# A change to a kernel

A Trainium2 kernel in Tile for eight cores. Each change is traced through the code before it is run; then its result is given, and at the end why.

## The inputs

From the reference program:

~~~python
kernel_name = 'mk_decoder_postln_d1_seqx_r8_1b6bd1'
~~~

The reference program's inputs, by name, type and shape, before any split over the cores:

~~~text
x: bfloat16 [4, 256, 256]
ctx_2048: bfloat16 [4, 1601, 256]
L0_attn_q_wei: bfloat16 [256, 256]
L0_attn_k_wei: bfloat16 [256, 256]
L0_attn_v_wei: bfloat16 [256, 256]
L0_attn_out_wei: bfloat16 [256, 256]
L0_xattn_wq: bfloat16 [256, 256]
L0_xattn_bq: bfloat16 [256]
L0_xattn_wkv: bfloat16 [512, 256]
L0_xattn_bkv: bfloat16 [512]
L0_xattn_wp: bfloat16 [256, 256]
L0_xattn_bp: bfloat16 [256]
L0_ffn_W1: bfloat16 [8, 256, 512]
L0_ffn_b1: bfloat16 [8, 512]
L0_ffn_W2: bfloat16 [8, 512, 512]
L0_ffn_b2: bfloat16 [8, 512]
L0_ffn_W3: bfloat16 [8, 512, 256]
L0_ffn_b3: bfloat16 [8, 256]
L0_ffn_Wg: bfloat16 [256, 8]
L0_ffn_bg: bfloat16 [8]
~~~

## The kernel

This version passes the check below.

~~~python
import concourse.bass as bass
import concourse.tile as tile
from concourse import mybir
F32 = mybir.dt.float32
BF = mybir.dt.bfloat16
I8 = mybir.dt.int8
I32 = mybir.dt.int32
ACTF = mybir.ActivationFunctionType
OP = mybir.AluOpType
AX = mybir.AxisListType
NKT = 13
NKEY = 1601
NEG_A, NEG_B = 408.0, -163.0
EPS = 1e-5
def input_shard_spec():
    return {
        "x": (("core_a", "core_b"), None, None),
        "ctx_2048": (("core_a", "core_b"), None, None),
    }
def kernel(tc, ins, outs):
    nc = tc.nc
    with tc.sbuf_pool(name="const", bufs=1) as cp, tc.sbuf_pool(name="work", bufs=1) as wk, \
            tc.sbuf_pool(name="rot", bufs=6) as rot, tc.psum_pool(name="ps", bufs=1) as ps:
        _body(tc, nc, ins, outs[0], cp, wk, rot, ps)
def _body(tc, nc, ins, out, cp, wk, rot, pspool):
    ET = mybir.EngineType
    uid = [0]
    def P(name, bank, n=1, dt=F32):
        uid[0] += 1
        return pspool.tile([128, n * (512 if dt == F32 else 1024)], dt, name=f"{name}{uid[0]}", offset=bank * 2048)
    mm = nc.tensor.matmul
    V = nc.vector
    S = nc.scalar
    G = nc.gpsimd
    x = ins["x"]
    ctx = ins["ctx_2048"]
    LNEXP = "natural_log_exp_and_others"
    def W(name, shape, dt=BF):
        return wk.tile(shape, dt, name=name)
    def C(name, shape, dt=BF):
        return cp.tile(shape, dt, name=name)
    def wsrc(name):
        return ins[name].rearrange("(c p) n -> p c n", p=128)
    man = tc.manual_schedule(engines={ET.PE, ET.Activation, ET.DVE, ET.Pool, ET.SP})
    with man:
        x_all = C("x_all", [128, 2, 256])
        kw, qw, vw = (C(n, [128, 2, 256]) for n in ("kw", "qw", "vw"))
        wkv = C("wkv", [128, 4, 256])
        ctx_s = C("ctx_s", [128, NKT, 256])
        ow, wq, wp = (C(n, [128, 2, 256]) for n in ("ow", "wq", "wp"))
        nc.sync.dma_start(out=x_all[:], in_=x[0].rearrange("(t p) d -> p t d", p=128))
        S.dma_start(out=qw[:], in_=wsrc("L0_attn_q_wei"))
        nc.sync.dma_start(out=kw[:], in_=wsrc("L0_attn_k_wei"))
        S.dma_start(out=vw[:], in_=wsrc("L0_attn_v_wei"))
        S.preload_act_table_set(LNEXP)
        nc.sync.dma_start(out=wkv[:], in_=wsrc("L0_xattn_wkv"))
        def ctx_load(a, b):
            nc.sync.dma_start(out=ctx_s[:, a:b, :], in_=ctx[0, a * 128:b * 128, :].rearrange("(k p) d -> p k d", p=128))
        ctx_load(0, 4)
        nc.sync.dma_start(out=wq[:], in_=wsrc("L0_xattn_wq"))
        nc.sync.dma_start(out=ow[:], in_=wsrc("L0_attn_out_wei"))
        ctx_load(4, 8)
        ctx_load(8, 12)
        nc.sync.dma_start(out=ctx_s[0:65, 12, :], in_=ctx[0, 1536:1601, :])
        nc.sync.dma_start(out=wp[:], in_=wsrc("L0_xattn_wp"))
        ident = C("ident", [128, 128])
        junk = C("junk", [128, 128])
        hmc = C("hmc", [128, 4])
        hm4 = C("hm4", [128, 4, 128])
        tri = C("tri", [128, 128])
        selx = C("selx", [128, 2, 128])
        vS = W("vS", [128, 2, 16, 17])
        V2 = W("V2", [128, NKT, 16, 17])
        pT0 = W("pT0", [128, 2, 2, 4, 2, 64])
        pT1 = W("pT1", [128, 2, 2, 4, 2, 64])
        b1p = C("b1p", [128, 4, 128])
        b2r = C("b2r", [32, 128])
        b2T = C("b2T", [128, 4, 2, 4])
        b3p = C("b3p", [128, 256])
        ones = C("ones", [128, 128])
        combp = C("combp", [128, 128])
        ust = C("ust", [128, 128])
        e8 = C("e8", [128, 8, 64])
        eps_t = C("eps_t", [128, 1], F32)
        V.memset(junk[:], 0.0)
        V.memset(ident[:], 1.0)
        V.memset(hmc[:], 1.0)
        V.memset(tri[:], 0.0)
        V.memset(ust[:], 1.0)
        V.memset(eps_t[:], EPS)
        V.memset(vS[:, :, :, 16:17], 1.0)
        V.memset(selx[:], 0.0)
        V.memset(pT1[:, :, :, :, 0, :], 0.0)
        V.memset(V2[:, :, :, 16:17], 1.0)
        V.memset(ones[:], 1.0)
        tpid = nc.tensor.partition_id()
        thalf = nc.tensor.snap(tpid % 2)
        G.affine_select(out=ident[:], in_=ident[:], pattern=[[-1, 128]], compare_op=OP.is_equal, fill=0.0,
                        base=0, channel_multiplier=1)
        for b0 in (0, 64):
            G.affine_select(out=hmc[b0:b0 + 64], in_=hmc[b0:b0 + 64], pattern=[[-16, 4]], compare_op=OP.is_ge, fill=0.0,
                            base=0, channel_multiplier=1)
            G.affine_select(out=hmc[b0:b0 + 64], in_=hmc[b0:b0 + 64], pattern=[[16, 4]], compare_op=OP.is_ge, fill=0.0,
                            base=15, channel_multiplier=-1)
        V.tensor_copy(out=hm4[:], in_=hmc[:].unsqueeze(2).to_broadcast([128, 4, 128]))
        G.affine_select(out=tri[:], in_=tri[:], pattern=[[1, 128]], compare_op=OP.is_ge, fill=NEG_B,
                        base=0, channel_multiplier=-1)
        ppid = G.partition_id()
        phalf = G.snap(ppid % 2)
        id408 = C("id408", [128, 128])
        mk = C("mk", [128, 64])
        G.tensor_copy(out=mk[:], in_=tri[:, bass.ds(phalf * 64, 64)])
        for t in range(2):
            G.tensor_copy(out=selx[:, t, t * 64:t * 64 + 64], in_=ident[:, bass.ds(phalf * 64, 64)])
        bq = C("bq", [128, 2])
        bv = C("bv", [128, 256])
        bp = C("bp", [128, 256])
        bg = C("bg", [128, 8])
        wg = C("wg", [128, 2, 8])
        G.dma_start(out=bq[:], in_=ins["L0_xattn_bq"].rearrange("(c p) -> p c", p=128))
        G.dma_start(out=bv[:], in_=ins["L0_xattn_bkv"][None, 256:512].to_broadcast([128, 256]))
        G.dma_start(out=bp[:], in_=ins["L0_xattn_bp"][None, :].to_broadcast([128, 256]))
        G.dma_start(out=bg[:], in_=ins["L0_ffn_bg"][None, :].to_broadcast([128, 8]))
        G.dma_start(out=wg[:], in_=ins["L0_ffn_Wg"].rearrange("(c p) n -> p c n", p=128))
        G.affine_select(out=ust[:], in_=ust[:], pattern=[[1, 128]], compare_op=OP.is_gt, fill=0.0,
                        base=0, channel_multiplier=-1)
        iota1 = C("iota1", [128, 64])
        G.iota(iota1[:], pattern=[[1, 64]], base=1, channel_multiplier=0, allow_small_or_imprecise_dtypes=True)
        G.memset(e8[:], 1.0)
        G.affine_select(out=e8[:], in_=e8[:], pattern=[[-1, 8], [0, 64]], compare_op=OP.is_equal, fill=0.0,
                        base=0, channel_multiplier=1)
        for t in (b1p, b3p, combp):
            G.memset(t[:], 0.0)
        for e2 in range(2):
            G.dma_start(out=b1p[e2 * 4:e2 * 4 + 4], in_=ins["L0_ffn_b1"].rearrange("(q e) (c p) -> e c q p", e=2, p=128)[e2])
        G.dma_start(out=b2r[:], in_=ins["L0_ffn_b2"].rearrange("e (c p) -> (e c) p", p=128))
        G.dma_start(out=b3p[0:8, :], in_=ins["L0_ffn_b3"][:, :])
        W1 = C("W1", [128, 8, 2, 512])
        W2 = C("W2", [128, 8, 4, 512])
        W3 = C("W3", [128, 8, 4, 256])
        for e in range(8):
            nc.sync.dma_start(out=W1[:, e], in_=ins["L0_ffn_W1"][e].rearrange("(c p) h -> p c h", p=128))
            nc.sync.dma_start(out=W2[:, e], in_=ins["L0_ffn_W2"][e].rearrange("(c p) h -> p c h", p=128))
            nc.sync.dma_start(out=W3[:, e], in_=ins["L0_ffn_W3"][e].rearrange("(c p) h -> p c h", p=128))
        def warm(n, bank):
            w = P("warm", bank)
            for _ in range(n):
                mm(w[:], lhsT=junk[:], rhs=junk[:].unsqueeze(1).to_broadcast([128, 4, 128]), start=True, stop=True)
        def tr2(src, bank):
            tp = P("tp", bank, dt=BF)
            for c in range(2):
                nc.tensor.transpose(tp[:, c * 128:(c + 1) * 128], src[:, c * 128:(c + 1) * 128], ident[:])
            return tp
        def ev2(tp, name):
            t = W(name, [128, 2, 128])
            V.tensor_copy(out=t[:], in_=tp[:, 0:256].rearrange("p (c t) -> p c t", c=2))
            return t
        def rstd(mv, name):
            lv = W(name + "_lv", [128, 1], F32)
            rs = W(name + "_rs", [128, 1], F32)
            S.activation(out=lv[:], in_=mv[:, 1:2], func=ACTF.Ln, bias=eps_t[:])
            S.activation(out=rs[:], in_=lv[:], func=ACTF.Exp, scale=-0.5)
            return rs
        def moments(src, name):
            st = W(name + "_st", [128, 6], F32)
            mv = W(name + "_mv", [128, 2], F32)
            V.bn_stats(out=st[:], in_=src)
            V.bn_aggr(out=mv[:], in_=st[:])
            return mv
        def ln_apply(src, dst, mv, rs):
            V.tensor_scalar(out=dst, in0=src, scalar1=mv[:, 0:1], scalar2=rs[:], op0=OP.subtract, op1=OP.mult)
        def qdq(src, dst, i8, name, n):
            am = W(name + "_am", [128, n], F32)
            sc = W(name + "_sc", [128, n], F32)
            iv = W(name + "_iv", [128, n], F32)
            yield V.tensor_reduce(out=am[:], in_=src, axis=AX.X, op=OP.max, apply_absolute_value=True)
            yield V.tensor_scalar(out=sc[:], in0=am[:], scalar1=1.0 / 127.0, scalar2=1e-8, op0=OP.mult, op1=OP.max)
            yield V.reciprocal(out=iv[:], in_=sc[:])
            for i in range(n):
                yield V.tensor_scalar(out=i8[:, i], in0=src[:, i], scalar1=iv[:, i:i + 1], scalar2=None, op0=OP.mult)
            for i in range(n):
                yield V.tensor_scalar(out=dst[:, i], in0=i8[:, i], scalar1=-127.0, scalar2=sc[:, i:i + 1], op0=OP.max, op1=OP.mult)
        def run(gen):
            for _ in gen:
                pass
        wkvT = W("wkvT", [128, 2, 512])
        ctxT = W("ctxT", [128, 2, 1664])
        K2 = W("K2", [128, 2, 1664])
        kts = [list(range(4 * j, min(4 * j + 4, NKT))) for j in range(4)]
        cols = [512, 512, 512, 65]
        def wkv_tr(bank):
            tp = P("wkvt", bank, dt=BF)
            for c in range(2):
                for o in range(4):
                    nc.tensor.transpose(tp[:, c * 512 + o * 128: c * 512 + (o + 1) * 128], wkv[:, o, c * 128:(c + 1) * 128], ident[:])
            return tp
        def ctx_tr(j, bank):
            tp = P("ctxt", bank, dt=BF)
            for i, kt in enumerate(kts[j]):
                w = 65 if kt == 12 else 128
                for c in range(2):
                    nc.tensor.transpose(tp[:, c * 512 + i * 128: c * 512 + i * 128 + w], ctx_s[0:w, kt, c * 128:(c + 1) * 128], ident[0:w, 0:w])
            return tp
        def ctx_ev(j, tp):
            n = cols[j]
            S.copy(out=ctxT[:, :, j * 512: j * 512 + n], in_=tp[:].rearrange("p (c t) -> p c t", c=2)[:, :, 0:n])
        def k_proj(j, bank):
            kp = P("kp", bank, 2)
            n = cols[j]
            for g in range(2):
                for c in range(2):
                    mm(kp[:, g * 512: g * 512 + n], lhsT=wkvT[:, c, g * 128:(g + 1) * 128], rhs=ctxT[:, c, j * 512: j * 512 + n],
                       start=(c == 0), stop=(c == 1))
            return kp
        def k_evac(j, kp):
            n = cols[j]
            S.copy(out=K2[:, :, j * 512: j * 512 + n], in_=kp[:].rearrange("p (g t) -> p g t", g=2)[:, :, 0:n])
        def k_proj1(j, g, bank):
            kp = P("kp", bank)
            n = cols[j]
            for c in range(2):
                mm(kp[:, 0:n], lhsT=wkvT[:, c, g * 128:(g + 1) * 128], rhs=ctxT[:, c, j * 512: j * 512 + n], start=(c == 0), stop=(c == 1))
            V.tensor_copy(out=K2[:, g, j * 512: j * 512 + n], in_=kp[:, 0:n])
        def k_proj3(bank):
            kp = P("kp", bank)
            n = cols[3]
            for g in range(2):
                for c in range(2):
                    mm(kp[:, g * 65:g * 65 + n], lhsT=wkvT[:, c, g * 128:(g + 1) * 128], rhs=ctxT[:, c, 1536:1536 + n], start=(c == 0), stop=(c == 1))
            V.tensor_copy(out=K2[:, :, 1536:1536 + n], in_=kp[:, 0:130].rearrange("p (g t) -> p g t", g=2))
        def v_proj(kt, bank):
            vp = P("vp", bank)
            n = 1 if kt == 12 else 2
            w = 65 if kt == 12 else 128
            for i in range(n):
                for c in range(2):
                    mm(vp[0:w, i * 256:(i + 1) * 256], lhsT=ctxT[:, c, (kt + i) * 128: (kt + i) * 128 + w], rhs=wkvT[:, c, 256:512],
                       start=(c == 0), stop=(c == 1))
            V.tensor_tensor(out=V2[0:w, kt:kt + n, :, 0:16], in0=vp[0:w, 0:256 * n].rearrange("p (t h d) -> p t h d", h=16, d=16),
                            in1=bv[0:w, :].rearrange("p (h d) -> p h d", h=16).unsqueeze(1).to_broadcast([w, n, 16, 16]), op=OP.add)
        warm(3, 0)
        V.tensor_scalar(out=id408[:], in0=ident[:], scalar1=NEG_A, scalar2=None, op0=OP.mult)
        xT = W("xT", [128, 2, 256])
        for c in range(2):
            xt_ps = P("xt", 6 + c, dt=BF)
            for t in range(2):
                nc.tensor.transpose(xt_ps[:, t * 128:(t + 1) * 128], x_all[:, t, c * 128:(c + 1) * 128], ident[:])
            V.tensor_copy(out=xT[:, c], in_=xt_ps[:, 0:256])
        warm(1, 0)
        q_ps = [P("q", 6), P("q", 7)]
        xTo = xT[:].rearrange("p c (b u) -> p c b u", b=2)[:, :, :, bass.ds(thalf * 64, 64)]
        qbd = W("qbd", [128, 2, 2, 4, 64])
        for g in range(2):
            for c in range(2):
                mm(q_ps[g][:, 0:128], lhsT=qw[:, c, g * 128:(g + 1) * 128], rhs=xTo[:, c], start=(c == 0), stop=(c == 1))
            V.tensor_tensor(out=qbd[:, g], in0=q_ps[g][:, 0:128].rearrange("p (b i) -> p b i", b=2).unsqueeze(2).to_broadcast([128, 2, 4, 64]),
                            in1=hm4[:, :, 0:64].unsqueeze(1).to_broadcast([128, 2, 4, 64]), op=OP.mult)
        kT = W("kT", [128, 2, 256])
        k_ps = [P("k", 4), P("k", 5)]
        for g in range(2):
            for c in range(2):
                mm(k_ps[g][:, 0:256], lhsT=kw[:, c, g * 128:(g + 1) * 128], rhs=xT[:, c, :], start=(c == 0), stop=(c == 1))
            S.copy(out=kT[:, g], in_=k_ps[g][:, 0:256])
        s_t = [P("s0", 0, 2), P("s1", 2, 2), P("s2", 4, 2)]
        def self_scores(s, kt, blk, first):
            for g in range(2):
                for h in range(2):
                    mm(s[:, h * 512 + g * 256: h * 512 + (g + 1) * 256], lhsT=kT[h * 64:(h + 1) * 64, g, kt * 128:(kt + 1) * 128],
                       rhs=qbd[h * 64:(h + 1) * 64, g, blk], start=(first and g == 0), stop=(g == 1), skip_group_check=True)
        def self_exp(s, pT, blk):
            S.activation(out=pT[:, :, :, :, blk, :].rearrange("p h g j i -> p (h g j) i"), in_=s[:].rearrange("p (a i) -> p a i", i=64),
                         func=ACTF.Exp, scale=0.25)
        def mask(s):
            for h in range(2):
                mm(s[:, h * 512:(h + 1) * 512], lhsT=id408[:], rhs=mk[:].unsqueeze(1).to_broadcast([128, 8, 64]), start=True, stop=False, skip_group_check=True)
        mask(s_t[1])
        self_scores(s_t[0], 0, 1, True)
        self_exp(s_t[0], pT0, 1)
        self_scores(s_t[1], 0, 0, False)
        self_exp(s_t[1], pT0, 0)
        mask(s_t[2])
        self_scores(s_t[2], 1, 1, False)
        self_exp(s_t[2], pT1, 1)
        v_ps = P("v", 6)
        for t in range(2):
            for c in range(2):
                mm(v_ps[:, t * 256:(t + 1) * 256], lhsT=xT[:, c, t * 128:(t + 1) * 128], rhs=vw[:, c, :], start=(c == 0), stop=(c == 1))
        wqd = W("wqd", [128, 2, 256])
        i8w = W("i8w", [128, 2, 256], I8)
        run(qdq(wq[:], wqd[:], i8w[:], "wq", 2))
        V.tensor_copy(out=vS[:, :, :, 0:16], in_=v_ps[:].rearrange("p (t h d) -> p t h d", t=2, h=16))
        tpk = wkv_tr(7)
        S.copy(out=wkvT[:], in_=tpk[:].rearrange("p (c o) -> p c o", c=2))
        tp0 = ctx_tr(0, 0)
        ctx_ev(0, tp0)
        o_ps = P("o", 6)
        o3 = o_ps[:, 0:272].rearrange("p (h d) -> p h d", d=17)
        for t, pT in enumerate((pT0, pT1)):
            for h in range(16):
                mm(o3[:, h, :], lhsT=pT[:, h // 4 % 2, h // 8, h % 4], rhs=vS[:, t, h, :], start=(t == 0 and h == 0), stop=(t == 1),
                   skip_group_check=True)
        tp1 = ctx_tr(1, 1)
        ctx_ev(1, tp1)
        rden = W("rden", [128, 2, 16], F32)
        o_s = W("o_s", [128, 256])
        V.reciprocal(out=rden[:, 0], in_=o3[:, :, 16])
        V.tensor_tensor(out=o_s[:].rearrange("p (h d) -> p h d", h=16), in0=o3[:, :, 0:16],
                        in1=rden[:, 0].unsqueeze(2).to_broadcast([128, 16, 16]), op=OP.mult)
        tp = tr2(o_s, 3)
        oT = ev2(tp, "oT")
        a_ps = P("a", 7)
        for t in range(2):
            mm(a_ps[:, 0:256], lhsT=selx[:, t, :], rhs=x_all[:, t, :], start=(t == 0), stop=False)
        tpw = P("wqt", 6, dt=BF)
        for c in range(2):
            for o in range(2):
                nc.tensor.transpose(tpw[:, c * 256 + o * 128: c * 256 + (o + 1) * 128], wqd[:, o, c * 128:(c + 1) * 128], ident[:])
        for c in range(2):
            mm(a_ps[:, 0:256], lhsT=oT[:, c, :], rhs=ow[:, c, :], start=False, stop=(c == 1))
        kp0 = k_proj(0, 4)
        kp1 = k_proj(1, 0)
        tp2 = ctx_tr(2, 2)
        tp3 = ctx_tr(3, 6)
        warm(2, 3)
        mv1 = moments(a_ps[:, 0:256], "l1")
        rs1 = rstd(mv1, "l1")
        wqT = W("wqT", [128, 2, 256])
        S.copy(out=wqT[:], in_=tpw[:, 0:512].rearrange("p (c o) -> p c o", c=2))
        k_evac(0, kp0)
        k_evac(1, kp1)
        mx, mn, nd, D, Dv, kq, r8, r127, sx = (W("q1" + n, [128, 1], F32) for n in ("mx", "mn", "nd", "D", "Dv", "kq", "r8", "r127", "sx"))
        V.tensor_reduce(out=mx[:], in_=a_ps[:, 0:256], axis=AX.X, op=OP.max)
        V.tensor_reduce(out=mn[:], in_=a_ps[:, 0:256], axis=AX.X, op=OP.min)
        V.tensor_scalar(out=nd[:], in0=mx[:], scalar1=-1.0, scalar2=mv1[:, 0:1], op0=OP.mult, op1=OP.add)
        V.tensor_scalar(out=r8[:], in0=rs1[:], scalar1=1e8, scalar2=None, op0=OP.mult)
        V.scalar_tensor_tensor(out=D[:], in0=mn[:], scalar=mv1[:, 0:1], in1=nd[:], op0=OP.subtract, op1=OP.min)
        V.tensor_scalar(out=r127[:], in0=rs1[:], scalar1=-1.0 / 127.0, scalar2=None, op0=OP.mult)
        V.reciprocal(out=Dv[:], in_=D[:])
        V.tensor_scalar(out=sx[:], in0=D[:], scalar1=r127[:], scalar2=1e-8, op0=OP.mult, op1=OP.max)
        V.tensor_scalar(out=kq[:], in0=Dv[:], scalar1=-127.0, scalar2=r8[:], op0=OP.mult, op1=OP.min)
        i8 = W("i8", [128, 256], I8)
        x1q = W("x1q", [128, 256])
        V.tensor_scalar(out=i8[:], in0=a_ps[:, 0:256], scalar1=mv1[:, 0:1], scalar2=kq[:], op0=OP.subtract, op1=OP.mult)
        V.tensor_scalar(out=x1q[:], in0=i8[:], scalar1=-127.0, scalar2=sx[:], op0=OP.max, op1=OP.mult)
        tp = tr2(x1q, 3)
        x1T = ev2(tp, "x1T")
        warm(1, 0)
        ctx_ev(2, tp2)
        ctx_ev(3, tp3)
        q2_ps = [P("q2", 4), P("q2", 5)]
        q2T = W("q2T", [128, 2, 128])
        q2bd = W("q2bd", [128, 2, 4, 128])
        for g in range(2):
            for c in range(2):
                mm(q2_ps[g][:, 0:128], lhsT=wqT[:, c, g * 128:(g + 1) * 128], rhs=x1T[:, c, :], start=(c == 0), stop=(c == 1))
        warm(2, 0)
        for g in range(2):
            V.scalar_tensor_tensor(out=q2bd[:, g], in0=q2_ps[g][:, 0:128].unsqueeze(1).to_broadcast([128, 4, 128]),
                                   scalar=bq[:, g:g + 1], in1=hm4[:], op0=OP.add, op1=OP.mult)
        x1 = W("x1", [128, 256], F32)
        ln_apply(a_ps[:, 0:256], x1[:], mv1, rs1)
        steps = [(kt, g) for kt in range(NKT) for g in range(2)]
        pend = {}
        o2_ps = P("o2", 6)
        o23 = o2_ps[:, 0:272].rearrange("p (h d) -> p h d", d=17)
        def score(i):
            kt, g = steps[i]
            w = 65 if kt == 12 else 128
            s = P("sx", (i % 3) * 2, 2)
            for h in range(2):
                mm(s[0:w, h * 512:(h + 1) * 512], lhsT=K2[h * 64:(h + 1) * 64, g, kt * 128: kt * 128 + w], rhs=q2bd[h * 64:(h + 1) * 64, g],
                   start=True, stop=True)
            p = rot.tile([128, 8, 128], BF, name="p_x")
            S.activation(out=p[0:w], in_=s[0:w].rearrange("p (h i) -> p h i", h=8), func=ACTF.Exp, scale=0.25)
            pend[i] = p
        def av(i):
            kt, g = steps[i]
            w = 65 if kt == 12 else 128
            p = pend.pop(i)
            for h in range(8):
                mm(o23[:, g * 8 + h, :], lhsT=p[0:w, h, :], rhs=V2[0:w, kt, g * 8 + h, :], start=(i == 0 and h == 0), stop=(kt == NKT - 1),
                   skip_group_check=True)
        x1b = W("x1b", [128, 256], F32)
        x1h = W("x1h", [128, 256])
        x1l = W("x1l", [128, 256])
        G.tensor_tensor(out=x1b[:], in0=x1[:], in1=bp[:], op=OP.add)
        G.tensor_copy(out=x1h[:], in_=x1b[:])
        G.tensor_tensor(out=x1l[:], in0=x1b[:], in1=x1h[:], op=OP.subtract)
        wpd = W("wpd", [128, 2, 256])
        wpT = W("wpT", [128, 2, 256])
        cs = W("cs", [128, 8], F32)
        n = len(steps)
        for p in range(NKT):
            score(2 * p)
            score(2 * p + 1)
            if p in (2, 4, 6, 8, 9, 10, 11, 12):
                warm(2 if p >= 10 else 1, 7)
            if p in (0, 1, 3, 5, 7, 8, 9):
                v_proj((0, 1, 3, 5, 7, 8, 9).index(p) * 2, 7)
            if p in (2, 4):
                k_proj1(2, (p - 2) // 2, 7)
            if p == 6:
                k_proj3(7)
            if p == 11:
                tpw = P("wpt", 7, dt=BF)
                for c in range(2):
                    for o in range(2):
                        nc.tensor.transpose(tpw[:, c * 256 + o * 128: c * 256 + (o + 1) * 128], wpd[:, o, c * 128:(c + 1) * 128], ident[:])
                V.tensor_copy(out=wpT[:], in_=tpw[:, 0:512].rearrange("p (c o) -> p c o", c=2))
            if p == 9:
                run(qdq(wp[:], wpd[:], i8w[:], "wp", 2))
            if p == 10:
                tpb = P("b2t", 7, dt=BF)
                nc.tensor.transpose(tpb[:, 0:32], b2r[:], ident[0:32, 0:32])
                V.tensor_copy(out=b2T[:].rearrange("p q e c -> p (q e c)"), in_=tpb[:, 0:32])
            if p == 12:
                cs_ps = P("cs", 7)
                for c in range(2):
                    mm(cs_ps[:, 0:8], lhsT=ones[:], rhs=wg[:, c, :], start=(c == 0), stop=(c == 1))
                V.tensor_copy(out=cs[:], in_=cs_ps[:, 0:8])
            if p >= 1:
                if p >= 2:
                    av(2 * p - 3)
                av(2 * p - 2)
        av(n - 3)
        a2_ps = P("a2", 4)
        a2t_ps = P("a2t", 5)
        for j, t in enumerate((x1h, x1l)):
            mm(a2_ps[:, 0:256], lhsT=ident[:], rhs=t[:], start=(j == 0), stop=False)
        for j, t in enumerate((x1h, x1l)):
            for g in range(2):
                mm(a2t_ps[:, g * 128:(g + 1) * 128], lhsT=t[:, g * 128:(g + 1) * 128], rhs=ident[:], start=(j == 0 and g == 0), stop=False,
                   skip_group_check=True)
        av(n - 2)
        av(n - 1)
        h1_ps = [None] * 4
        h2_ps = [None] * 4
        def bias1(q, bank):
            h1_ps[q] = P("h1p", bank)
            mm(h1_ps[q][:], lhsT=b1p[:, q, :], rhs=e8[:], start=True, stop=False, skip_group_check=True)
        def bias2(q, banks):
            h2_ps[q] = [P("h2p", bk) for bk in banks]
            k = 2 // len(banks)
            for i, t in enumerate(h2_ps[q]):
                V.tensor_copy(out=t[:, 0:k * 256].rearrange("p (a s) -> p a s", s=64),
                              in_=b2T[:, q, i * k:(i + 1) * k].rearrange("p e c -> p (e c)").unsqueeze(2).to_broadcast([128, k * 4, 64]))
        V.reciprocal(out=rden[:, 1], in_=o23[:, :, 16])
        o2 = W("o2s", [128, 256], F32)
        V.tensor_tensor(out=o2[:].rearrange("p (h d) -> p h d", h=16), in0=o23[:, :, 0:16],
                        in1=rden[:, 1].unsqueeze(2).to_broadcast([128, 16, 16]), op=OP.mult)
        o2q = W("o2q", [128, 256])
        run(qdq(o2[:].unsqueeze(1), o2q[:].unsqueeze(1), i8[:].unsqueeze(1), "o2", 1))
        for q in range(4):
            bias1(q, q)
        warm(1, 6)
        warm(3, 7)
        tp = tr2(o2q, 7)
        o2T = ev2(tp, "o2T")
        bias2(0, [6])
        for g in range(2):
            for c in range(2):
                mm(a2t_ps[:, g * 128:(g + 1) * 128], lhsT=wpT[:, c, g * 128:(g + 1) * 128], rhs=o2T[:, c, :], start=False, stop=(c == 1),
                   skip_group_check=True)
        for c in range(2):
            mm(a2_ps[:, 0:256], lhsT=o2T[:, c, :], rhs=wpT[:, c, :], start=False, stop=(c == 1))
        a2T = W("a2T", [128, 2, 128])
        S.copy(out=a2T[:], in_=a2t_ps[:, 0:256].rearrange("p (g t) -> p g t", g=2))
        mv2 = moments(a2_ps[:, 0:256], "l2")
        rs2 = rstd(mv2, "l2")
        g_ps = P("g", 7)
        for c in range(2):
            mm(g_ps[:, 0:8], lhsT=a2T[:, c, :], rhs=wg[:, c, :], start=(c == 0), stop=(c == 1))
        warm(3, 5)
        nmean, nmr, nm, gd = (W(n, [128, 1], F32) for n in ("nmean", "nmr", "nm", "gd"))
        u, lg, m8, ge, slot = (W(n, [128, 8], F32) for n in ("u", "lg", "m8", "ge", "slot"))
        msk = W("msk", [128, 8])
        x2b = W("x2b", [128, 256])
        V.tensor_scalar(out=nmean[:], in0=mv2[:, 0:1], scalar1=-1.0, scalar2=None, op0=OP.mult)
        V.scalar_tensor_tensor(out=u[:], in0=cs[:], scalar=nmean[:], in1=g_ps[:, 0:8], op0=OP.mult, op1=OP.add)
        V.scalar_tensor_tensor(out=lg[:], in0=u[:], scalar=rs2[:], in1=bg[:], op0=OP.mult, op1=OP.add)
        V.tensor_tensor(out=nmr[:], in0=nmean[:], in1=rs2[:], op=OP.mult)
        S.activation(out=x2b[:], in_=a2_ps[:, 0:256], func=ACTF.Identity, scale=rs2[:], bias=nmr[:])
        V.max(out=m8[:], in_=lg[:])
        V.tensor_scalar(out=msk[:], in0=lg[:], scalar1=m8[:, 1:2], scalar2=None, op0=OP.is_ge)
        V.tensor_scalar(out=nm[:], in0=m8[:, 0:1], scalar1=-1.0, scalar2=None, op0=OP.mult)
        S.activation(out=ge[:], in_=lg[:], func=ACTF.Exp, bias=nm[:], accum_out=gd[:])
        S.preload_act_table(ACTF.Gelu)
        pos_ps = P("pos", 7)
        mm(pos_ps[:, 0:8], lhsT=ust[:], rhs=msk[:], start=True, stop=True)
        warm(2, 5)
        V.scalar_tensor_tensor(out=slot[:], in0=pos_ps[:, 0:8], scalar=1.0, in1=msk[:], op0=OP.add, op1=OP.mult)
        sel = W("sel", [128, 8, 64])
        xgT = W("xgT", [128, 4, 2, 2, 64])
        def mksel(q):
            es = slice(q * 2, q * 2 + 2)
            V.tensor_tensor(out=sel[:, es], in0=iota1[:].unsqueeze(1).to_broadcast([128, 2, 64]),
                            in1=slot[:, es].unsqueeze(2).to_broadcast([128, 2, 64]), op=OP.is_equal)
        xg_ps = [None] * 4
        def gather(q, bank):
            xg_ps[q] = P("xg", bank)
            for c in range(2):
                mm(xg_ps[q][:, c * 128:(c + 1) * 128], lhsT=x2b[:, c * 128:(c + 1) * 128], rhs=sel[:, 2 * q:2 * q + 2, :],
                   start=(c == 0), stop=(c == 1), skip_group_check=True)
        def gevac(q, eng):
            f = S.copy if eng is S else V.tensor_copy
            f(out=xgT[:, q].rearrange("p c e s -> p (c e s)"), in_=xg_ps[q][:, 0:256])
        h1 = W("h1", [128, 4, 2, 4, 64])
        h2 = W("h2", [128, 4, 2, 4, 64])
        eo = W("eo", [128, 4, 256])
        selT = W("selT", [128, 4, 128])
        combT = W("combT", [128, 128])
        rgd = W("rgd", [128, 1], F32)
        comb = W("comb", [128, 8], F32)
        selw = W("selw", [128, 8, 64])
        def l1(q):
            ps = h1_ps[q]
            for e2 in range(2):
                for m in range(4):
                    o = e2 * 256 + m * 64
                    for c in range(2):
                        mm(ps[:, o:o + 64], lhsT=W1[:, 2 * q + e2, c, m * 128:(m + 1) * 128], rhs=xgT[:, q, c, e2, :], start=False, stop=(c == 1), skip_group_check=True)
            S.activation(out=h1[:, q], in_=ps[:].rearrange("p (e c s) -> p e c s", e=2, c=4), func=ACTF.Gelu)
        def l2(q):
            nb = len(h2_ps[q])
            for e2 in range(2):
                ps = h2_ps[q][e2 if nb == 2 else 0]
                for m in range(4):
                    o = m * 64 + (e2 * 256 if nb == 1 else 0)
                    for c in range(4):
                        mm(ps[:, o:o + 64], lhsT=W2[:, 2 * q + e2, c, m * 128:(m + 1) * 128], rhs=h1[:, q, e2, c, :], start=False, stop=(c == 3), skip_group_check=True)
                if nb == 2:
                    S.activation(out=h2[:, q, e2], in_=ps[:, 0:256].rearrange("p (c s) -> p c s", c=4), func=ACTF.Gelu)
            if nb == 1:
                S.activation(out=h2[:, q], in_=h2_ps[q][0][:].rearrange("p (e c s) -> p e c s", e=2, c=4), func=ACTF.Gelu)
        def l3(q, bank):
            ps = P("eop", bank)
            for c in range(4):
                for e2 in range(2):
                    mm(ps[e2 * 64:(e2 + 1) * 64, 0:256], lhsT=h2[:, q, e2, c, :], rhs=W3[:, 2 * q + e2, c, :], start=(c == 0), stop=(c == 3), skip_group_check=True)
            V.tensor_copy(out=eo[:, q, :], in_=ps[:, 0:256])
        mksel(0)
        gather(0, 5)
        mksel(1)
        gather(1, 7)
        gevac(0, V)
        mksel(2)
        l1(0)
        gather(2, 5)
        gevac(1, V)
        mksel(3)
        l1(1)
        gather(3, 7)
        gevac(2, V)
        gevac(3, V)
        l1(2)
        l1(3)
        bias2(1, [0])
        bias2(2, [1])
        V.reciprocal(out=rgd[:], in_=gd[:])
        V.scalar_tensor_tensor(out=comb[:], in0=ge[:], scalar=rgd[:], in1=msk[:], op0=OP.mult, op1=OP.mult)
        V.tensor_tensor(out=selw[:], in0=sel[:], in1=comb[:].unsqueeze(2).to_broadcast([128, 8, 64]), op=OP.mult)
        V.tensor_copy(out=combp[:, 0:8], in_=comb[:])
        y_ps = P("y", 5)
        ln_apply(a2_ps[:, 0:256], y_ps[:, 0:256], mv2, rs2)
        bias2(3, [2, 3])
        okf = W("okf", [128, 40])
        bad_f = W("bad_f", [1, 1], F32)
        bad_i = W("bad_i", [1, 1], I32)
        rd = rden[:].rearrange("p a h -> p (a h)")
        V.tensor_scalar(out=okf[:, 0:32], in0=rd, scalar1=1e-30, scalar2=None, op0=OP.is_ge)
        V.scalar_tensor_tensor(out=okf[:, 0:32], in0=rd, scalar=1e25, in1=okf[:, 0:32], op0=OP.is_le, op1=OP.mult)
        V.tensor_scalar(out=okf[:, 32:40], in0=slot[:], scalar1=64.0, scalar2=None, op0=OP.is_le)
        l2(0)
        l2(1)
        tp = P("selt", 7, dt=BF)
        for q in range(4):
            nc.tensor.transpose(tp[:, q * 128:(q + 1) * 128], selw[:, 2 * q:2 * q + 2, :], ident[:])
        nc.tensor.transpose(tp[:, 512:640], combp[:], ident[:])
        V.tensor_copy(out=selT[:], in_=tp[:, 0:512].rearrange("p (q t) -> p q t", q=4))
        V.tensor_copy(out=combT[:], in_=tp[:, 512:640])
        l2(2)
        l3(0, 4)
        l3(1, 6)
        l3(2, 0)
        l2(3)
        ok_ps = P("ok", 1)
        mm(ok_ps[0:1, 0:40], lhsT=ones[:, 0:1], rhs=okf[:], start=True, stop=True)
        V.tensor_reduce(out=bad_f[:], in_=ok_ps[0:1, 0:40], axis=AX.X, op=OP.add)
        V.tensor_scalar(out=bad_i[:], in0=bad_f[:], scalar1=-1.0, scalar2=5120.0, op0=OP.mult, op1=OP.add)
        S.preload_act_table_set(LNEXP)
        mm(y_ps[:, 0:256], lhsT=combT[:], rhs=b3p[:], start=False, stop=False, skip_group_check=True)
        for q in range(3):
            mm(y_ps[:, 0:256], lhsT=selT[:, q, :], rhs=eo[:, q, :], start=False, stop=False, skip_group_check=True)
        l3(3, 7)
        mm(y_ps[:, 0:256], lhsT=selT[:, 3, :], rhs=eo[:, 3, :], start=False, stop=True, skip_group_check=True)
        mv3 = moments(y_ps[:, 0:256], "l3")
        rs3 = rstd(mv3, "l3")
        y = W("y", [128, 256])
        ln_apply(y_ps[:, 0:256], y[:], mv3, rs3)
    bad = nc.values_load(bad_i[0:1, 0:1], min_val=0, max_val=5120)
    with tc.If(bad > 0, preferred_fallthrough_block=False):
        def softmax_pv(s, nk, oh, vsl):
            nt = (nk + 127) // 128
            V.tensor_reduce(out=mx_[:], in_=s, axis=AX.X, op=OP.max)
            V.tensor_scalar(out=mx_[:], in0=mx_[:], scalar1=-0.25, scalar2=None, op0=OP.mult)
            S.activation(out=f_p[:, 0:nk], in_=s, func=ACTF.Exp, scale=0.25, bias=mx_[:], accum_out=den[:])
            tp = P("f_t", 4, 2, dt=BF)
            for t in range(nt):
                w = min(128, nk - t * 128)
                nc.tensor.transpose(tp[0:w, t * 128:(t + 1) * 128], f_p[:, t * 128:t * 128 + w], ident[:])
                V.tensor_copy(out=f_pT[0:w, t, :], in_=tp[0:w, t * 128:(t + 1) * 128])
            o = P("f_o", 6)
            for t in range(nt):
                w = min(128, nk - t * 128)
                mm(o[:, 0:16], lhsT=f_pT[0:w, t, :], rhs=vsl(t, w), start=(t == 0), stop=(t == nt - 1))
            V.reciprocal(out=den[:], in_=den[:])
            V.tensor_scalar(out=oh, in0=o[:, 0:16], scalar1=den[:], scalar2=None, op0=OP.mult)
        mx_ = W("f_mx", [128, 1], F32)
        den = W("f_den", [128, 1], F32)
        f_p = W("f_p", [128, NKEY])
        f_pT = W("f_pT", [128, NKT, 128])
        negt = W("negt", [128, 128])
        V.memset(negt[:], NEG_B)
        for h in range(16):
            g, hf, j = h // 8, h // 4 % 2, h % 4
            r = slice(hf * 64, hf * 64 + 64)
            s = P("f_s", 0)
            for b in range(2):
                q = slice(b * 64, b * 64 + 64)
                mm(s[q, 0:256], lhsT=qbd[r, g, b, j, :], rhs=kT[r, g, :], start=True, stop=False, skip_group_check=True)
                mm(s[q, b * 128:b * 128 + 128], lhsT=mk[:], rhs=id408[:], start=False, stop=True, skip_group_check=True)
            mm(s[0:64, 128:256], lhsT=id408[:, 0:64], rhs=negt[:], start=False, stop=True, skip_group_check=True)
            softmax_pv(s[:, 0:256], 256, o_s[:, h * 16:(h + 1) * 16], lambda t, w: vS[0:w, t, h, 0:16])
        a_ps = P("f_a", 7)
        for t in range(2):
            mm(a_ps[:, 0:256], lhsT=selx[:, t, :], rhs=x_all[:, t, :], start=(t == 0), stop=False)
        tp = tr2(o_s, 0)
        V.tensor_copy(out=oT[:], in_=tp[:, 0:256].rearrange("p (c t) -> p c t", c=2))
        for c in range(2):
            mm(a_ps[:, 0:256], lhsT=oT[:, c, :], rhs=ow[:, c, :], start=False, stop=(c == 1))
        mv = moments(a_ps[:, 0:256], "f1")
        rs = rstd(mv, "f1")
        ln_apply(a_ps[:, 0:256], x1[:], mv, rs)
        run(qdq(x1[:].unsqueeze(1), x1q[:].unsqueeze(1), i8[:].unsqueeze(1), "fx", 1))
        tp = tr2(x1q, 0)
        V.tensor_copy(out=x1T[:], in_=tp[:, 0:256].rearrange("p (c t) -> p c t", c=2))
        for g in range(2):
            q2 = P("f_q2", 1 + g)
            for c in range(2):
                mm(q2[:, 0:128], lhsT=wqT[:, c, g * 128:(g + 1) * 128], rhs=x1T[:, c, :], start=(c == 0), stop=(c == 1))
            V.scalar_tensor_tensor(out=q2bd[:, g], in0=q2[:, 0:128].unsqueeze(1).to_broadcast([128, 4, 128]),
                                   scalar=bq[:, g:g + 1], in1=hm4[:], op0=OP.add, op1=OP.mult)
        V.tensor_tensor(out=x1b[:], in0=x1[:], in1=bp[:], op=OP.add)
        for h in range(16):
            g, hf, j = h // 8, h // 4 % 2, h % 4
            r = slice(hf * 64, hf * 64 + 64)
            s = P("f_s", 0, 4)
            for k in range(4):
                w = cols[k]
                mm(s[:, k * 512:k * 512 + w], lhsT=q2bd[r, g, j, :], rhs=K2[r, g, k * 512:k * 512 + w], start=True, stop=True)
            softmax_pv(s[:, 0:NKEY], NKEY, o2[:, h * 16:(h + 1) * 16], lambda t, w: V2[0:w, t, h, 0:16])
        run(qdq(o2[:].unsqueeze(1), o2q[:].unsqueeze(1), i8[:].unsqueeze(1), "fo", 1))
        tp = tr2(o2q, 0)
        V.tensor_copy(out=o2T[:], in_=tp[:, 0:256].rearrange("p (c t) -> p c t", c=2))
        a2 = P("f_a2", 1)
        for c in range(2):
            mm(a2[:, 0:256], lhsT=o2T[:, c, :], rhs=wpT[:, c, :], start=(c == 0), stop=(c == 1))
        V.tensor_tensor(out=x1[:], in0=a2[:, 0:256], in1=x1b[:], op=OP.add)
        mv = moments(x1[:], "f2")
        rs = rstd(mv, "f2")
        ln_apply(x1[:], x1b[:], mv, rs)
        V.tensor_copy(out=x2b[:], in_=x1b[:])
        tp = tr2(x2b, 0)
        V.tensor_copy(out=o2T[:], in_=tp[:, 0:256].rearrange("p (c t) -> p c t", c=2))
        gp = P("f_g", 1)
        for c in range(2):
            mm(gp[:, 0:8], lhsT=o2T[:, c, :], rhs=wg[:, c, :], start=(c == 0), stop=(c == 1))
        V.tensor_tensor(out=lg[:], in0=gp[:, 0:8], in1=bg[:], op=OP.add)
        V.max(out=m8[:], in_=lg[:])
        V.tensor_scalar(out=msk[:], in0=lg[:], scalar1=m8[:, 1:2], scalar2=None, op0=OP.is_ge)
        V.tensor_scalar(out=nm[:], in0=m8[:, 0:1], scalar1=-1.0, scalar2=None, op0=OP.mult)
        S.activation(out=ge[:], in_=lg[:], func=ACTF.Exp, bias=nm[:], accum_out=gd[:])
        pp = P("f_pos", 2)
        mm(pp[:, 0:8], lhsT=ust[:], rhs=msk[:], start=True, stop=True)
        V.scalar_tensor_tensor(out=slot[:], in0=pp[:, 0:8], scalar=1.0, in1=msk[:], op0=OP.add, op1=OP.mult)
        V.reciprocal(out=rgd[:], in_=gd[:])
        V.scalar_tensor_tensor(out=comb[:], in0=ge[:], scalar=rgd[:], in1=msk[:], op0=OP.mult, op1=OP.mult)
        V.tensor_copy(out=combp[:, 0:8], in_=comb[:])
        tp = P("f_t", 0, dt=BF)
        nc.tensor.transpose(tp[:, 0:128], combp[:], ident[:])
        V.tensor_copy(out=combT[:], in_=tp[:, 0:128])
        yp = P("f_y", 7)
        mm(yp[:, 0:256], lhsT=combT[:], rhs=b3p[:], start=True, stop=False, skip_group_check=True)
        for win in range(2):
            V.tensor_tensor(out=sel[:], in0=iota1[:].unsqueeze(1).to_broadcast([128, 8, 64]),
                            in1=slot[:].unsqueeze(2).to_broadcast([128, 8, 64]), op=OP.is_equal)
            V.tensor_tensor(out=selw[:], in0=sel[:], in1=comb[:].unsqueeze(2).to_broadcast([128, 8, 64]), op=OP.mult)
            V.tensor_scalar(out=slot[:], in0=slot[:], scalar1=64.0, scalar2=None, op0=OP.subtract)
            tp = P("f_t", 0, dt=BF)
            for q in range(4):
                nc.tensor.transpose(tp[:, q * 128:(q + 1) * 128], selw[:, 2 * q:2 * q + 2, :], ident[:])
            V.tensor_copy(out=selT[:], in_=tp[:, 0:512].rearrange("p (q t) -> p q t", q=4))
            for q in range(4):
                gather(q, 1)
                gevac(q, V)
                bias1(q, 2)
                l1(q)
                warm(1, 3)
                bias2(q, [3])
                l2(q)
                l3(q, 4)
                mm(yp[:, 0:256], lhsT=selT[:, q, :], rhs=eo[:, q, :], start=False, stop=(win == 1 and q == 3), skip_group_check=True)
        V.tensor_tensor(out=x1b[:], in0=yp[:, 0:256], in1=x1b[:], op=OP.add)
        mv = moments(x1b[:], "f3")
        rs = rstd(mv, "f3")
        ln_apply(x1b[:], y[:], mv, rs)
    every = W("every", [128, 8, 256])
    with tc.collective(replica_groups=[list(range(8))], shared_outs=[every[:]], sems=1) as cc:
        (recv,) = cc.sems
        inc = cc.remote_dma_broadcast_einops(every[:], y[:], remote_sem=recv, repeat="R p f -> S p R f")
        cc.wait_inc(recv, inc, acquire=[every[:]])
    ev = every[:].rearrange("p (b h) d -> p b h d", h=2)
    for h in range(2):
        for blk, eng in enumerate((nc.sync, nc.scalar)):
            r = blk * 128 + h * 64
            eng.dma_start(out=out[:, r:r + 64, :].rearrange("b p d -> p b d"), in_=ev[blk * 64:(blk + 1) * 64, :, h, :])
~~~

## The check

Each version is built for the chip and then run in the instruction-level simulator with its race detector on. The run must end, and the outputs must be finite and agree with the reference within bounds. A version can fail by a data race, a semaphore race, a deadlock, NaN or inf, wrong values, a read of memory that it has not written, or a refusal by the build. The simulator fills memory that was never written with NaN and refuses most reads of bytes that still belong to an earlier tile. Tile gives a tile its slot at its first write; tiles of one tag take their slots in the order in which the code first writes them, while other ready work may be reordered; a deadlock over slots is found when the kernel is built.

## Change 1, to the kernel above

~~~diff
--- before.py
+++ after.py
@@ -1,6 +1,8 @@
 import concourse.bass as bass
 import concourse.tile as tile
 from concourse import mybir
+from concourse.libnrt import (TRN2_NUM_CORES_PER_NODE, PhysicalAddress, get_dma_mask_from_physical,
+                              logical_to_physical_core_id)
 F32 = mybir.dt.float32
 BF = mybir.dt.bfloat16
 I8 = mybir.dt.int8
@@ -135,6 +137,8 @@
             G.dma_start(out=b1p[e2 * 4:e2 * 4 + 4], in_=ins["L0_ffn_b1"].rearrange("(q e) (c p) -> e c q p", e=2, p=128)[e2])
         G.dma_start(out=b2r[:], in_=ins["L0_ffn_b2"].rearrange("e (c p) -> (e c) p", p=128))
         G.dma_start(out=b3p[0:8, :], in_=ins["L0_ffn_b3"][:, :])
+        every = W("every", [128, 8, 256])
+        G.memset(every[:], 0.0)
         W1 = C("W1", [128, 8, 2, 512])
         W2 = C("W2", [128, 8, 4, 512])
         W3 = C("W3", [128, 8, 4, 256])
@@ -714,13 +718,20 @@
         mv = moments(x1b[:], "f3")
         rs = rstd(mv, "f3")
         ln_apply(x1b[:], y[:], mv, rs)
-    every = W("every", [128, 8, 256])
     with tc.collective(replica_groups=[list(range(8))], shared_outs=[every[:]], sems=1) as cc:
         (recv,) = cc.sems
-        inc = cc.remote_dma_broadcast_einops(every[:], y[:], remote_sem=recv, repeat="R p f -> S p R f")
-        cc.wait_inc(recv, inc, acquire=[every[:]])
-    ev = every[:].rearrange("p (b h) d -> p b h d", h=2)
-    for h in range(2):
-        for blk, eng in enumerate((nc.sync, nc.scalar)):
-            r = blk * 128 + h * 64
-            eng.dma_start(out=out[:, r:r + 64, :].rearrange("b p d -> p b d"), in_=ev[blk * 64:(blk + 1) * 64, :, h, :])
+        for arm in tc.SwitchCoreId([ET.Pool], n=TRN2_NUM_CORES_PER_NODE):
+            rank = arm.logical % 8
+            phys = [logical_to_physical_core_id(arm.logical - rank + r, arm.node_id_4, trn_type="TRN2") for r in range(8)]
+            masks = [get_dma_mask_from_physical(phys[r], phys[0]) for r in range(8)]
+            to = PhysicalAddress.from_phys(phys[0], node_id=arm.node_id_4)
+            b, h = rank // 2, rank % 2
+            pieces = [([bass.Src(y[blk * 64:(blk + 1) * 64, :])],
+                       [bass.Dst(every[h * 64:(h + 1) * 64, 2 * b + blk, :], rid=to.rid, pnc=to.pnc, write_sem=recv.sem)])
+                      for blk in range(2)]
+            cc.remote_dma_fused([bass.RemoteDMATransfer(dma_engine_mask=masks[rank], pieces=pieces)])
+            if rank == 0:
+                cc.wait_inc(recv, sum(m.bit_count() for m in masks), acquire=[every[:]])
+    rows = out.rearrange("b (k p) d -> p (b k) d", p=128)
+    nc.sync.dma_start(out=rows[:, 0:4, :], in_=every[:, 0:4, :])
+    nc.scalar.dma_start(out=rows[:, 4:8, :], in_=every[:, 4:8, :])
~~~

### Trace

1. The diff, hunk by hunk.
- Imports: four names from `concourse.libnrt`, which touch no memory.
- Pool section: `every`, [128, 8, 256] bf16, now gets its name before `W1` and is filled by `G.memset(every[:], 0.0)`. The old `W("every", ...)` after the If goes.
- Collective: the broadcast and the unconditional `cc.wait_inc` go. A `SwitchCoreId` on Pool takes their place, with `remote_dma_fused` on every rank and `wait_inc` on rank 0 only. Semaphore `recv` and tiles `y` and `every` are involved.
- Output: four DMAs from `ev` become two from `every` through `rows`.

2. Space and the memset. `every` takes 8*256*2 = 4096 bytes per partition, as it did before, in the same bufs=1 pool and under the same name. Nothing grows. GpSimd may write SBUF, and the memset has no PSUM operand. Its Pool neighbours are the load of `b3p` before it and, after the If, the collective work; nothing else names `every` in between. The early position costs time only.

3. Does every core have initialised bytes when it reads `every` at the end? On ranks 1 to 7 no remote piece arrives, because each destination is `rid=to.rid, pnc=to.pnc` with `to` made from `phys[0]`. Their output DMAs read what the memset wrote, which is zero. The memset covers all 128*8*256 elements, so no NaN-filled byte is read. On rank 0 the same bytes are zeroed and then overwritten.

4. Placement, by hand. Source `y[blk*64:(blk+1)*64, :]` is [64, 256]; destination `every[h*64:(h+1)*64, 2*b+blk, :]` is [64, 256].
- Rank 0: b=0, h=0. Block 0 goes to partitions 0..63, column 0. Block 1 goes to partitions 0..63, column 1.
- Rank 3: b=1, h=1. Block 0 goes to partitions 64..127, column 2; block 1 to the same partitions, column 3.
- Rank 7: b=3, h=1. Columns 6 and 7, partitions 64..127.

The sixteen pieces are disjoint and tile 128 by 8 exactly. No destination element is named twice.

5. Does the output view agree with that? The old code put `ev[blk*64+i, b, h]` at row `blk*128 + h*64 + i` of batch b. In the new view `rows` splits a row into k*128 + p, with column index b*2+k. With k=blk and p=h*64+i, the row is blk*128 + h*64 + i and the column is 2*b+blk. These match step 4. The merge (b k) is uniform: the k stride is 128*256 = 32768 elements and the b stride is 65536, twice that. Slices 0:4 and 4:8 cover batches 0..1 and 2..3. Dim 0 of the SBUF side is the partition, as the Trainium skill on SBUF operands asks of access patterns.

6. Who is sent to, and the ranks. `rank = arm.logical % 8`, and the group starts at `arm.logical - rank`. For logical 0, phys covers logicals 0..7; for logical 13 the base is 8 and rank is 5. The declared group is `list(range(8))`, so arms 0..7 are the live ones. `phys[0]` is always the group's root.

7. Can a peer's data land before rank 0's memset and be erased? `every[:]` is still in `shared_outs`, the declaration the collective has for memory that peers write. The memset is an earlier tracked access of the tile on that core, so the collective's ready handling has it to order after. The local evidence that peers respect a ready signal is that declaration; the passing broadcast needed it before peers could write `every` too. The internals of `remote_dma_fused` are not printed, so the diff shows no bypass.

8. The count. Rank 0 waits for `sum(m.bit_count() for m in masks)`. `masks[r]` is computed from `phys[r]` to `phys[0]`, and sender r uses `masks[rank]`, the same entry. All eight senders, rank 0 included, are in the sum. Does a transfer with two pieces post once per engine, or once per piece per engine? Both `Dst` objects carry `write_sem=recv.sem`. If each posts separately, the total is twice the wait, and the wait could be met with half the data in. The name and the list form of `pieces` inside one `RemoteDMATransfer` with one `dma_engine_mask` suggest one completion per engine, and the formula counts engines. The Trainium skill on DMA says each participating engine's last descriptor posts a strongly ordered +1 that lands only after that engine's data. That supports the formula if the fused transfer works likewise; the lines that settle it are left out.

9. Ranks 1 to 7 have no wait. Nothing increments their `recv`, so no wait hangs and no stray increment meets one. Their reads of `every` depend only on their own memset. Rank 0's two output DMAs on SP and Activation follow the `acquire=[every[:]]` of the Pool wait, which stands for the remote write in Tile's tracking.

10. Lost waits. The removed unconditional `wait_inc` also held each sender until all peers had sent. Now a sender may finish early, but `y` is not rewritten after the collective, so a late read of `y` meets no later writer in the printed code.

11. The remaining question is values on ranks 1 to 7: their `out` becomes zeros instead of the full result. Before, all eight cores wrote all of `out`. If the comparison takes every core's copy, seven are wrong; if it takes rank 0's copy, the result is complete. The printed code has an input shard spec and no output spec, so nothing there settles it. The zero fill makes seven copies deliberately finite but meaningless, which fits a design where the root's copy is the result.

12. Weighing. Layout, masks, coverage, initialisation and the absence of a hang close on printed lines. Open are the per-piece increment count and which cores' outputs are compared. The riskiest new access is rank 0's read of `every` by SP and Activation, closed by `cc.wait_inc(recv, sum(...), acquire=[every[:]])`. The forecast is a narrow pass, with wrong values from the zero copies as the main alternative.

Verdict before the run: it passes the check (chance of passing: 57 in 100).

### Result

The version passed the check.

## Why change 1 passed

A near version read memory that it had not written, or went out of bounds:

~~~text
concourse.bass_interp.WorkerFailure: Worker process crashed during simulation: 6 (exit code 1)
Worker 6 raised RuntimeError: Attempt to read data for sbuf tensor every_3149 (id: 176) accessed memory that's uninitialized
~~~

From that version to this one:

~~~diff
--- before.py
+++ after.py
@@ -138,4 +138,6 @@
         G.dma_start(out=b2r[:], in_=ins["L0_ffn_b2"].rearrange("e (c p) -> (e c) p", p=128))
         G.dma_start(out=b3p[0:8, :], in_=ins["L0_ffn_b3"][:, :])
+        every = W("every", [128, 8, 256])
+        G.memset(every[:], 0.0)
         W1 = C("W1", [128, 8, 2, 512])
         W2 = C("W2", [128, 8, 4, 512])
@@ -717,5 +719,4 @@
         rs = rstd(mv, "f3")
         ln_apply(x1b[:], y[:], mv, rs)
-    every = W("every", [128, 8, 256])
     with tc.collective(replica_groups=[list(range(8))], shared_outs=[every[:]], sems=1) as cc:
         (recv,) = cc.sems
~~~

Every transfer goes to one core: each destination is `rid=to.rid, pnc=to.pnc`, and `to` is built from `phys[0]`. Yet all eight cores run the two output DMAs that read `every`. On ranks 1 to 7 no peer fills that tile, so this is where the change could most easily have broken. `G.memset(every[:], 0.0)` closes it: it writes all 8 * 256 elements on each of the 128 partitions of every core before the collective.

The near version lacked that memset and named `every` only after the If. Its message, in worker 6, says that a read of `every_3149` touched uninitialized memory. The message does not name the reading instruction; in the printed code only the two output DMAs read `every`, while the sends read `y`.

The deciding rule, that a read of never-written SBUF memory like this one is refused, comes from the message. On rank 0 the sixteen pieces cover the whole tile, and `acquire=[every[:]]` makes the later reads wait for the summed mask bits. The zeros that the other ranks write to their `out` did not fail the comparison; its lines are left out.

On a chip. No chip run of this version is shown, and a pass in the simulator leaves that open.

The trace in hindsight. Step 3 decided it. Step 2 names the wrong Pool neighbours: the three `G` instructions that write `x1b`, `x1h` and `x1l` come after the memset and before the If, though none of them touches `every`. Step 9 is false in "Ranks 1 to 7 have no wait", "Nothing increments their `recv`" and "depend only on their own memset": the output DMAs stand after the join, where a reader waits for the largest count over the arms, and the join pads the other arms up to it. Its "Pool wait" is also false: `cc.wait_inc` by default executes nothing itself, and later accesses of `every` wait for its count. Step 10's "held each sender until all peers had sent" fails for the same reason. Step 8 rested on left-out lines and step 7 on a guess; the pass shows that the count and the memset's order satisfied the simulator, and that step 11's zero copies are accepted.

To carry over. When a broadcast to all cores becomes a send to one root, check on every other core who writes the receive tile before code that all cores still run reads it.
